# A change to a kernel

A Trainium2 kernel in Tile. Each change is traced through the code before it is run; then its result is given, and at the end why.

## The reference

~~~python
import numpy as np
import jax
import jax.numpy as jnp
def _softmax(x, axis=-1):
    return jax.nn.softmax(x, axis=axis)
def _gelu(x):
    return jax.nn.gelu(x, approximate=True)
def _silu(x):
    return jax.nn.silu(x)
def _sigmoid(x):
    return jax.nn.sigmoid(x)
def _layernorm(x, axis=-1, eps=1e-05):
    m = jnp.mean(x, axis=axis, keepdims=True)
    v = jnp.var(x, axis=axis, keepdims=True)
    return (x - m) / jnp.sqrt(v + eps)
def _scatter_add(tgt, idx, src, axis=0):
    return tgt.at[idx].add(src)
def _segment_sum(src, seg, n):
    return jax.ops.segment_sum(src, seg, n)
kernel_name = 'mk_gnn_preln_d1_gnn_r8_4bba0d'
def setup_inputs(seed: int=0):
    np.random.seed(seed)
    _w = jnp.asarray
    def _rec_inputs():
        import jax
        import jax.numpy as jnp
        _gk = jax.random.key(seed)
        x = -0.000202 + 1 * jax.random.normal(jax.random.fold_in(_gk, 1), (12500, 128), jnp.float32)
        src = jax.random.randint(jax.random.fold_in(_gk, 2), (400000,), 0, 12500, jnp.int32)
        dst = jnp.minimum((12500 * jax.random.uniform(jax.random.fold_in(_gk, 3), (400000,)) ** 2.0).astype(jnp.int32), 99999)
        _o = jnp.argsort(dst, stable=True)
        src = src[_o]
        dst = dst[_o]
        edge_attr_20 = jax.random.uniform(jax.random.fold_in(_gk, 12), (400000, 20), jnp.float32, 0.0, 1)
        edge_weight = jax.random.uniform(jax.random.fold_in(_gk, 13), (400000,), jnp.float32, 0.0, 0.999998)
        return (x, src, dst, edge_attr_20, edge_weight)
    x, src, dst, edge_attr_20, edge_weight = _rec_inputs()
    def _L0_gnn_setup():
        import jax, jax.numpy as jnp
        import numpy as np
        from jax.scipy.special import erf
        N_NODES = 6250
        N_EDGES = 100000
        N_BASIS = 128
        N_RBF = 20
        N_FILT = 128
        def smu(x, alpha=0.01, mu=2.5):
            return ((1 + alpha) * x + (1 - alpha) * x * erf(mu * (1 - alpha) * x)) / 2
        key = jax.random.key(seed)
        ks = jax.random.split(key, 16)
        x = jax.random.normal(ks[0], (N_NODES, N_BASIS), dtype=jnp.float32)
        f_ij = jax.random.uniform(ks[1], (N_EDGES, N_RBF), dtype=jnp.float32)
        rcut_ij = jax.random.uniform(ks[2], (N_EDGES,), dtype=jnp.float32)
        idx_i = jnp.sort(jax.random.randint(ks[3], (N_EDGES,), 0, N_NODES))
        idx_j = jax.random.randint(ks[4], (N_EDGES,), 0, N_NODES)
        s = lambda n: 1.0 / np.sqrt(n)
        W_in2f = jax.random.normal(ks[5], (N_FILT, N_BASIS), dtype=jnp.float32) * s(N_BASIS)
        W_f1 = jax.random.normal(ks[6], (N_FILT, N_RBF), dtype=jnp.float32) * s(N_RBF)
        b_f1 = jnp.zeros((N_FILT,), jnp.float32)
        W_f2 = jax.random.normal(ks[7], (N_FILT, N_FILT), dtype=jnp.float32) * s(N_FILT)
        b_f2 = jnp.zeros((N_FILT,), jnp.float32)
        W_o1 = jax.random.normal(ks[8], (N_BASIS, N_FILT), dtype=jnp.float32) * s(N_FILT)
        b_o1 = jnp.zeros((N_BASIS,), jnp.float32)
        W_o2 = jax.random.normal(ks[9], (N_BASIS, N_BASIS), dtype=jnp.float32) * s(N_BASIS)
        b_o2 = jnp.zeros((N_BASIS,), jnp.float32)
        return dict(x=x, f_ij=f_ij, rcut_ij=rcut_ij, idx_i=idx_i, idx_j=idx_j, W_in2f=W_in2f, W_f1=W_f1, b_f1=b_f1, W_f2=W_f2, b_f2=b_f2, W_o1=W_o1, b_o1=b_o1, W_o2=W_o2, b_o2=b_o2)
    _L0_gnn_all = _L0_gnn_setup()
    _L0_gnn_in = {k: v for k, v in _L0_gnn_all.items() if k in ('W_in2f', 'W_f1', 'b_f1', 'W_f2', 'b_f2', 'W_o1', 'b_o1', 'W_o2', 'b_o2')}
    del _L0_gnn_all
    return {'x': x, 'src': src, 'dst': dst, 'edge_attr_20': edge_attr_20, 'edge_weight': edge_weight, 'L0_gnn_W_in2f': _L0_gnn_in['W_in2f'], 'L0_gnn_W_f1': _L0_gnn_in['W_f1'], 'L0_gnn_b_f1': _L0_gnn_in['b_f1'], 'L0_gnn_W_f2': _L0_gnn_in['W_f2'], 'L0_gnn_b_f2': _L0_gnn_in['b_f2'], 'L0_gnn_W_o1': _L0_gnn_in['W_o1'], 'L0_gnn_b_o1': _L0_gnn_in['b_o1'], 'L0_gnn_W_o2': _L0_gnn_in['W_o2'], 'L0_gnn_b_o2': _L0_gnn_in['b_o2']}
def reference(x, src, dst, edge_attr_20, edge_weight, L0_gnn_W_in2f, L0_gnn_W_f1, L0_gnn_b_f1, L0_gnn_W_f2, L0_gnn_b_f2, L0_gnn_W_o1, L0_gnn_b_o1, L0_gnn_W_o2, L0_gnn_b_o2):
    import jax
    import jax.numpy as jnp
    def _L0_gnn_ref(x, f_ij, rcut_ij, idx_i, idx_j, W_in2f, W_f1, b_f1, W_f2, b_f2, W_o1, b_o1, W_o2, b_o2):
        import jax, jax.numpy as jnp
        import numpy as np
        from jax.scipy.special import erf
        N_NODES = 6250
        N_EDGES = 100000
        N_BASIS = 128
        N_RBF = 20
        N_FILT = 128
        def smu(x, alpha=0.01, mu=2.5):
            return ((1 + alpha) * x + (1 - alpha) * x * erf(mu * (1 - alpha) * x)) / 2
        h = x @ W_in2f.T
        Wij = smu(f_ij @ W_f1.T + b_f1) @ W_f2.T + b_f2
        Wij = Wij * rcut_ij[:, None]
        x_ij = h[idx_j] * Wij
        agg = jax.ops.segment_sum(x_ij, idx_i, num_segments=h.shape[0])
        out = smu(agg @ W_o1.T + b_o1) @ W_o2.T + b_o2
        return out
    h = jnp.maximum(_layernorm(x, axis=-1), 0.0)
    x = x + _L0_gnn_ref(h, edge_attr_20, edge_weight, src, dst, L0_gnn_W_in2f, L0_gnn_W_f1, L0_gnn_b_f1, L0_gnn_W_f2, L0_gnn_b_f2, L0_gnn_W_o1, L0_gnn_b_o1, L0_gnn_W_o2, L0_gnn_b_o2)
    return x
_drawn_inputs = setup_inputs
def setup_inputs(seed=0):
    import zlib
    import numpy as np
    out = dict(_drawn_inputs(seed))
    spreads = {'L0_gnn_b_f1': (0.0, 0.1),
     'L0_gnn_b_f2': (0.0, 0.1),
     'L0_gnn_b_o1': (0.0, 0.1),
     'L0_gnn_b_o2': (0.0, 0.1)}
    factors = {}
    for name, (base, spread) in spreads.items():
        noise = np.random.default_rng([zlib.crc32(name.encode()), seed]).standard_normal(out[name].shape)
        drawn = base * np.exp(spread * noise) if base else spread * noise
        out[name] = jnp.asarray(drawn.astype(out[name].dtype))
    for name, factor in factors.items():
        out[name] = (out[name] * factor).astype(out[name].dtype)
    return out
~~~

## The kernel

This version passes the check below. Parts that the changes do not touch are left out, as marked.

~~~python
import math
from contextlib import ExitStack
import concourse.bass as bass
import concourse.tile as tile
from concourse import mybir
from concourse._compat import with_exitstack
from concourse.masks import make_identity
F32 = mybir.dt.float32
BF = mybir.dt.bfloat16
I32 = mybir.dt.int32
F16 = mybir.dt.float16
AF = mybir.ActivationFunctionType
# ... lines 13 to 15 left out
PSUM = bass.MemoryType.PSUM
P = 128
EPS = 1e-5
ALPHA, MU = 0.01, 2.5
ZS = MU * (1.0 - ALPHA) * math.sqrt(2.0)
GC = (1.0 - ALPHA) / ZS
LIN = ALPHA / GC
SUP = 8
GRP = 4
WIN = 128
PARTS = (59, 59, 59, 59, 48, 37, 27, 27, 16)
SIGMA = 5.8
ROW = P + 1
BIG = 32768.0
ZP = 128
# ... lines 31 to 52 left out
):
    nc = tc.nc
    N, D = x.shape
    R, E = f_t.shape
    NT = E // P
    assert D == P and E % P == 0
    NB = (N + P - 1) // P
# ... lines 60 to 62 left out
    def bin_rows(t, b, n):
        return t[b * P:(b + n) * P, :].rearrange("(b p) f -> p b f", p=P)
    sups = chunks(NT, SUP)
    NS = len(sups)
    eps_of, left = [], NS
# ... lines 68 to 74 left out
    EPOCHS = len(eps_of)
    CAP, ZMIN = [], []
# ... lines 77 to 81 left out
    Q = [c // P for c in CAP]
    ROWS = 2 * max(Q)
    SPAN = [ROWS // q for q in Q]
    assert all(NB * c < 1 << 24 and c < BIG for c in CAP)
    const = ctx.enter_context(tc.tile_pool(name="const", bufs=1))
    dram = ctx.enter_context(tc.tile_pool(name="dram", bufs=1, space=bass.MemoryType.DRAM))
    h_dram = dram.tile([N + WIN, 3 * D], BF, name="h_dram")
    rel_dram = dram.tile([1, E], BF, name="rel_dram")
    bufs = [dram.tile([NB * CAP[k], ROW], F32, name=f"buf{k}") for k in range(EPOCHS)]
# ... lines 91 to 93 left out
    ident = const.tile([P, P], F32, name="ident")
    make_identity(nc, ident)
    eps = const.tile([P, 1], F32, name="eps")
# ... lines 97 to 99 left out
    pcol = const.tile([P, 1], F32, name="pcol")
    nc.gpsimd.iota(pcol, pattern=[[0, 1]], base=0, channel_multiplier=1,
                   allow_small_or_imprecise_dtypes=True)
# ... lines 103 to 107 left out
    nc.vector.tensor_scalar(lift, ident, BIG, None, op0=ALU.mult)
    nc.vector.scalar_tensor_tensor(tri, irow, pcol, lift, op0=ALU.is_gt, op1=ALU.add)
# ... lines 110 to 115 left out
    CH = 4 * P
# ... lines 117 to 121 left out
    hi_b = const.tile([P, NT], BF, name="hi_b")
    lo_b = const.tile([P, NT], BF, name="lo_b")
    w_sb = const.tile([P, NT], F32, name="w_sb")
    base_i = const.tile([1, NS], I32, name="base_i")
    agg = const.tile([P, NB * P], F32, name="agg")
    w_in = const.tile([P, P], F32, name="w_in")
    w_f1 = const.tile([P, P], F32, name="w_f1")
    w_f2 = const.tile([P, P], F32, name="w_f2")
    b2 = const.tile([P, 1], F32, name="b2")
    b2row = const.tile([1, P], F32, name="b2row")
    b1 = const.tile([P, 1], F32, name="b1")
    bz = const.tile([P, 1], F32, name="bz")
    w_o1 = const.tile([P, P], F32, name="w_o1")
    w_o2 = const.tile([P, P], F32, name="w_o2")
    bo2 = const.tile([P, P], F32, name="bo2")
    CB = 2
    zero = const.tile([ZP, CB * max(c - z for c, z in zip(CAP, ZMIN)) * ROW // ZP], F32, name="zero")
    cleans = [(b, n) for b, n in chunks(NB - 1, CB)] + [(NB - 1, 1)]
    def clear(k, c, engine):
        b, n = cleans[c]
        if b == NB - 1:
            m = CAP[k] * ROW // ZP
            rows = bufs[k][b * CAP[k]:(b + 1) * CAP[k], :].rearrange("(p s) r -> p (s r)", p=ZP)
            for o, w in chunks(m, zero.shape[1]):
                engine.dma_start(rows[:, o:o + w], zero[:, :w])
            return None
        m = (CAP[k] - ZMIN[k]) * ROW // ZP
        rows = bufs[k][b * CAP[k]:(b + n) * CAP[k], :].rearrange("(b c) r -> b c r", c=CAP[k])[:, ZMIN[k]:, :]
        return engine.dma_start(rows.rearrange("b (p s) r -> p b (s r)", p=ZP),
                                zero[:, :n * m].rearrange("p (b m) -> p b m", b=n))
    HEAD = 4
    BY = 50
    x_sb = agg.rearrange("p (b d) -> p b d", d=D)
    mv = const.tile([P, NB, 2], F32, name="mv")
    rstd = const.tile([P, NB], F32, name="rstd")
    def stats(pool, b):
        st = pool.tile([P, 6], F32, name="st")
        nc.vector.bn_stats(st, x_sb[:, b, :])
        nc.vector.bn_aggr(mv[:, b, :], st)
    def deviations(a, b):
        nc.scalar.activation(rstd[:, a:b], mv[:, a:b, 1], AF.Sqrt, bias=eps)
        nc.vector.reciprocal(rstd[:, a:b], rstd[:, a:b])
    def rows_of_h(b, n, xn, xt, left, hs, psum):
        def normed():
            for j in range(n):
                nc.vector.tensor_scalar(xn[:, j], x_sb[:, b + j, :], mv[:, b + j, 0:1], rstd[:, b + j:b + j + 1],
                                        op0=ALU.subtract, op1=ALU.mult)
        def turned():
            pt = kept[0] = psum("pt")
            for j in range(n):
                nc.tensor.transpose(pt[:, j, :], xn[:, j], ident)
        def cut():
            nc.scalar.activation(xt[:, :n], kept[0][:, :n], AF.Relu)
        def product():
            ph = kept[0] = psum("ph")
            for j in range(n):
                nc.tensor.matmul(ph[:, j, :], xt[:, j, :], w_in, start=True, stop=True)
        def first_part():
            nc.scalar.activation(hs[:, :n, 0, :], kept[0][:, :n], AF.Copy)
            nc.vector.tensor_sub(left[:, :n], kept[0][:, :n], hs[:, :n, 0, :])
        def other_parts():
            nc.scalar.activation(hs[:, :n, 1, :], left[:, :n], AF.Copy)
            nc.vector.tensor_sub(hs[:, :n, 2, :], left[:, :n], hs[:, :n, 1, :])
            nc.sync.dma_start(h_dram[b * P:(b + n) * P, :].rearrange("(b p) d -> p b d", p=P),
                              hs[:, :n].rearrange("p n k d -> p n (k d)"))
        kept = [None]
        return [normed, turned, cut, product, first_part, other_parts]
    units = [(b, n, P) for b, n in chunks(NB - 1, GRP)] + [(NB - 1, 1, LASTB)]
# ... lines 190 to 192 left out
    def old_rows(unit, xr, queue):
        b, n, rows = unit
        if rows == P:
            queue.dma_start(xr[:, :n, :], bin_rows(x, b, n))
        else:
            queue.dma_start(xr[:rows, 0, :], x[b * P:N, :])
    def with_bias(unit, xr, engine):
        b, n, rows = unit
        engine.tensor_add(xr[:rows, :n], xr[:rows, :n], bo2[:rows].unsqueeze(1).to_broadcast([rows, n, P]))
    def half(unit, po, ge):
        w = width(unit)
        nc.tensor.matmul(po[:, :w], w_o1, agg[:, unit[0] * P:unit[0] * P + w], start=True, stop=True)
        nc.scalar.activation(ge[:, :w], po[:, :w], AF.Gelu, scale=ZS, bias=bz)
    def bent(unit, po, ge, sm):
        w = width(unit)
        nc.vector.scalar_tensor_tensor(sm[:, :w], po[:, :w], LIN, ge[:, :w], op0=ALU.mult, op1=ALU.add)
    def rest(unit, sm, py):
        b, n, rows = unit
        for j in range(n):
            nc.tensor.matmul(py[:rows, j, :], sm[:, j * P:j * P + rows], w_o2, start=True, stop=True)
    def stored(unit, py, xr, ys, queue):
        b, n, rows = unit
        nc.vector.tensor_add(ys[:rows, :n], py[:rows, :n], xr[:rows, :n, :])
        if rows == P:
            queue.dma_start(bin_rows(out, b, n), ys[:, :n])
        else:
            queue.dma_start(out[b * P:N, :], ys[:rows, 0])
    with tc.tile_pool(name="ld", bufs=4) as ld, \
            tc.tile_pool(name="edge", bufs=2) as edge, \
            tc.tile_pool(name="cnt", bufs=3) as cnt, \
            tc.tile_pool(name="msg", bufs=6) as msg, \
            tc.tile_pool(name="row", bufs=4) as rowp, \
            tc.tile_pool(name="ps2", bufs=2, space=PSUM) as ps2, \
            tc.tile_pool(name="ps1", bufs=1, space=PSUM) as ps1, \
            tc.manual_schedule(engines={ET.PE, ET.DVE, ET.Activation, ET.SP}):
        irow_ps = ps1.tile([P, GRP * P], F32, name="irow_ps")[:, 0:P]
# ... lines 229 to 236 stand in the diff
        def bank(name):
            return ps2.tile([P, GRP, P], F32, name="pg")
        def head_of(c):
            a, n = c * CH, min(CH, NT - c * CH)
# ... lines 241 to 250 stand in the diff
            def fetched():
                nc.sync.dma_start(di, dst_col[:, a:a + n])
                nc.sync.dma_start(si, src_col[:, a:a + n])
# ... lines 254 to 259 stand in the diff
                flat = pb.rearrange("p j e -> p (j e)")[:, :m * SUP].rearrange("p (s t) -> p s t", t=SUP)
                nc.tensor.matmul(flat, ones1, base_f[:, :m].unsqueeze(2).to_broadcast([1, m, SUP]),
                                 start=True, stop=True)
            def lowered():
                nc.vector.tensor_sub(rel, rel, kept[0].rearrange("p j e -> p (j e)")[:, :n])
            def turned():
                pd = kept[0] = bank("pd")
                for j, (o, w) in enumerate(cells):
                    nc.tensor.transpose(pd[:w, j, :], rel[:, o:o + w], ident)
            def written():
                w = cells[-1][1]
                whole = len(cells) - (w < P)
                if whole:
                    nc.scalar.activation(rb[:, :whole], kept[0][:, :whole], AF.Copy)
                    nc.sync.dma_start(rel_dram[0, a * P:(a + whole * P) * P].rearrange("(c t e) -> t c e", t=P, e=P),
                                      rb[:, :whole])
                if w < P:
                    nc.scalar.activation(rb[:w, whole], kept[0][:w, whole], AF.Copy)
                    nc.sync.dma_start(rel_dram[0, (a + whole * P) * P:(a + n) * P].rearrange("(t e) -> t e", e=P),
                                      rb[:w, whole])
            def limits():
                nc.vector.tensor_reduce(lh[:, 0, c:c + 1], rel, op=ALU.min, axis=AX.X)
                nc.vector.tensor_reduce(lh[:, 1, c:c + 1], rel, op=ALU.max, axis=AX.X)
            def bounded():
                most = edge.tile([1, 1], F32, name="most")
                nc.vector.tensor_reduce(most, base_f[:, :early], op=ALU.max, axis=AX.X)
# ... lines 286 to 326 stand in the diff
        epoch = [k for k, (a, n) in enumerate(eps_of) for _ in range(n)]
        first = {a * PER: k for k, (a, n) in enumerate(eps_of)}
        loaded, onehot, bins_of, slots, hidden, taken = {}, {}, {}, {}, {}, {}
        def load(s):
            if s >= NS:
                return
            t0, nt = sups[s]
            e0, n = t0 * P, nt * P
# ... lines 335 to 346 stand in the diff
            at = nc.sync.value_load(base_i[0:1, s:s + 1], min_val=0, max_val=N)
            nc.sync.dma_start(hw, h_dram[bass.ds(at, WIN), :])
            loaded[s] += (hw,)
        def pick(s):
            if s >= NS:
                return
            n = sups[s][1] * P
            oh = edge.tile([P, SUP * P], BF, name="oh", bufs=3)
            nc.vector.tensor_scalar(oh[:, :n], loaded[s][1][:, :n], pcol, None, op0=ALU.is_equal)
# ... lines 356 to 361 stand in the diff
            t, n = groups[g]
            po = cnt.tile([P, GRP, NB], F16, name="po")
            nc.vector.tensor_tensor(po[:, :n], irow_ps[:, :NB].unsqueeze(1).to_broadcast([P, n, NB]),
                                    hi_b[:, t:t + n].unsqueeze(2).to_broadcast([P, n, NB]), op=ALU.is_equal)
            co = cnt.tile([P, GRP + 1, NB], F16, name="co")
# ... lines 367 to 373 stand in the diff
                pl, cl, nl = last.pop(0)
                nc.vector.tensor_add(co[:, 0], cl[:, nl - 1], pl[:, nl - 1])
            more = g + 1 in first or g + 1 in (NG, BY)
            for j in range(1, n + more):
                nc.vector.tensor_add(co[:, j], co[:, j - 1], po[:, j - 1])
            last[0] = (po, co, n)
            bins_of[g] = (po, co)
        counts = {}
        def count(g):
            if g >= NG:
                return
            n = groups[g][1]
            po, co = bins_of.pop(g)
            pc = ps1.tile([P, GRP, P], F32, name="pc")[:, :, 0:NB]
            nc.tensor.matmul(pc[:, :n], ones_h, co[:, :n], start=True, stop=False)
            nc.tensor.matmul(pc[:, :n], tri, po[:, :n], start=False, stop=True)
            counts[g] = pc
            if g + 1 == BY:
                pt = ps1.tile([P, GRP * P], F32, name="ph")[:, :NB]
                nc.tensor.matmul(pt, ones_h, co[:, n], start=True, stop=True)
                mm = cnt.tile([P, 2], F32, name="mm")
                nc.vector.tensor_reduce(mm[:, 0:1], pt[:, :NB - 1], op=ALU.max, axis=AX.X)
                nc.vector.tensor_scalar(bad[:, 3:4], mm[:, 0:1], float(ZMIN[0]), None, op0=ALU.is_gt)
            if g + 1 in first or g + 1 == NG:
                k = epoch[g // PER]
                pt = ps1.tile([P, GRP, P], F32, name="ph")[:, 0, :NB]
# ... lines 400 to 402 left out
                nc.vector.tensor_reduce(mm[:, 1:2], pt[:, :NB - 1], op=ALU.min, axis=AX.X)
                i = 4 + 2 * k
                nc.vector.tensor_scalar(bad[:, i:i + 1], mm[:, 0:1], float(CAP[k]), None, op0=ALU.is_gt)
                nc.vector.tensor_scalar(bad[:, i + 1:i + 2], mm[:, 1:2], float(ZMIN[k]), None, op0=ALU.is_lt)
        def read(g):
            if g >= NG:
                return
            n = groups[g][1]
            sl = cnt.tile([P, GRP], F32, name="sl")
            pc = counts.pop(g)
            for j in range(n):
                jk = cnt.tile([P, NB], F32, name="jk")
                nc.scalar.activation(jk, pc[:, j], AF.Relu, bias=nbig, accum_out=sl[:, j:j + 1])
            slots[g] = sl
        def number(g):
            if g >= NG:
                return
            (t, n), k = groups[g], epoch[g // PER]
            t0, hic = begins[k]
            ix = cnt.tile([P, GRP], I32, name="ix", bufs=8)
            nc.vector.scalar_tensor_tensor(ix[:, :n], slots.pop(g)[:, :n], float(CAP[k] - 1), hic[:, t - t0:t - t0 + n],
# ... lines 424 to 426 left out
        def hide(g):
            if g >= NG or g // PER >= SOON:
                return
            n = groups[g][1] * P
            o = g % PER * GRP * P
            pu = ps1.tile([P, GRP * P], F32, name="pu")
            nc.tensor.matmul(pu[:, :n], w_f1, loaded[g // PER][0][:, o:o + n], start=True, stop=True)
            units_of[g] = pu
        def bend(g):
            if g >= NG or g // PER >= SOON:
                return
            n = groups[g][1] * P
            ge = edge.tile([P, GRP * P], F32, name="ge")
            nc.scalar.activation(ge[:, :n], units_of[g][:, :n], AF.Gelu, scale=ZS)
            hidden[g] = ge
        def smooth(g):
            if g >= NG or g // PER >= SOON:
                return
            n = groups[g][1] * P
            sm = edge.tile([P, GRP * P], F32, name="sm")
            nc.vector.scalar_tensor_tensor(sm[:, :n], units_of.pop(g)[:, :n], LIN, hidden[g][:, :n],
                                           op0=ALU.mult, op1=ALU.add)
            hidden[g] = sm
        rows_of = {}
        def gather(g):
            if g >= NG:
                return
            n = groups[g][1] * P
            o = g % PER * GRP * P
            oh, hw = onehot[g // PER], loaded[g // PER][2]
            ph = ps1.tile([P, GRP * P], F32, name="ph")
            for q in range(3):
                nc.tensor.matmul(ph[:, :n], hw[:, q * D:(q + 1) * D], oh[:, o:o + n], start=(q == 0), stop=(q == 2))
            rows_of[g] = ph
        def take(g):
            if g >= NG or g // PER >= SOON:
                return
            n = groups[g][1] * P
            hg = edge.tile([P, GRP * P], F32, name="hg")
            nc.scalar.activation(hg[:, :n], rows_of[g][:, :n], AF.Copy)
            rows_of[g] = hg
        pws = {}
        def weigh(g):
            if g >= NG or g // PER >= SOON:
                return
            n = groups[g][1] * P
            pw = ps1.tile([P, GRP * P], F32, name="pw")
            nc.tensor.matmul(pw[:, :n], w_f2, hidden.pop(g)[:, :n], start=True, stop=True)
            pws[g] = pw
# ... lines 476 to 481 left out
        def ahead_load(g):
            s = g // PER
            t0, nt = sups[s]
# ... lines 485 to 501 left out
        def ahead_weigh(g):
            n = groups[g][1] * P
            pw = ps1.tile([P, GRP * P], F32, name="pw")
            nc.tensor.matmul(pw[:, :n], w_f2, hidden.pop(g)[:, :n], start=True, stop=True)
            pws[g] = pw
        def ahead_keep(g):
            n = groups[g][1] * P
            o = g % PER * GRP * P
            wx = edge.tile([P, GRP * P], F32, name="ge")
            nc.scalar.activation(wx[:, :n], pws.pop(g)[:, :n], AF.Copy)
            nc.sync.dma_start(filters[g // PER - SOON][:, o:o + n], wx[:, :n])
        mixed = {}
        def mix(g):
            if g >= NG:
                return
            n = groups[g][1] * P
            mt = edge.tile([P, GRP * P], F32, name="mt")
            if g // PER >= SOON:
                o = g % PER * GRP * P
                pws[g] = loaded[g // PER][0][:, o:o + n]
            nc.vector.scalar_tensor_tensor(mt[:, :n], pws.pop(g)[:, :n], b2, rows_of.pop(g)[:, :n],
                                           op0=ALU.add, op1=ALU.mult)
            mixed[g] = mt
        def turn(g):
            n = groups[g][1]
            pt = ps1.tile([P, GRP, P], F32, name="pt")
            mt = mixed.pop(g)
            for j in range(n):
                nc.tensor.transpose(pt[:, j, :], mt[:, j * P:(j + 1) * P], ident)
            mixed[g] = pt
        def send(g):
            t, n = groups[g]
            ms = msg.tile([P, GRP, ROW], F32, name="ms")
            nc.vector.tensor_copy(ms[:, :n, P], lo_b[:, t:t + n])
            pt = mixed.pop(g)
            for j in range(n):
                nc.scalar.activation(ms[:, j, 0:P], pt[:, j], AF.Copy, scale=w_sb[:, t + j:t + j + 1])
            k, ix = epoch[g // PER], taken.pop(g)
            for j in range(n):
                i = nc.gpsimd.indirect_dma_start(
                    out=bufs[k][:, :], out_offset=bass.IndirectOffsetOnAxis(ap=ix[:, j:j + 1], axis=0),
# ... lines 543 to 551 left out
        for k in range(EPOCHS):
            cs = list(range(-(-NB // SPAN[k])))
# ... lines 554 to 557 left out
        def fetch(k, c):
# ... lines 559 to 561 left out
            n = min(SPAN[k], NB - b)
            rw = rowp.tile([P, ROWS, ROW], F32, name="rw")
            nc.sync.dma_start(rw[:, :n * Q[k]].rearrange("p (b q) r -> p b (q r)", b=n),
                              bufs[k][b * CAP[k]:(b + n) * CAP[k], :].rearrange("(b p q) r -> p b (q r)", b=n, p=P))
            rows_in[c] = rw
        def choose(k, c):
# ... lines 568 to 570 left out
            m = min(SPAN[k], NB - b) * Q[k]
            se = rowp.tile([P, ROWS, P], F32, name="se", bufs=2)
            nc.vector.tensor_tensor(se[:, :m], irow_ps.unsqueeze(1).to_broadcast([P, m, P]),
                                    rows_in[c][:, :m, P:P + 1].to_broadcast([P, m, P]), op=ALU.is_equal)
            sel[c] = se
        def add(k, b, q):
# ... lines 577 to 584 left out
                             stop=(q == Q[k] - 1))
            if q < Q[k] - 1:
                return
            if i == SPAN[k] - 1 or b == NB - 1:
                rows_in.pop(c), sel.pop(c)
                fetch(k, behind(k, c, AHEAD))
            if g == GRP - 1 or b == NB - 1:
                dst = agg[:, (b - g) * P:(b + 1) * P]
                src = pgs[0][:, :g + 1].rearrange("p b n -> p (b n)")
                if k == 0:
                    nc.vector.tensor_copy(dst, src)
                else:
                    nc.vector.tensor_add(dst, dst, src)
        AHEAD = 4
        def begin(k):
            for c in order_of[k][:AHEAD]:
                fetch(k, c)
        def parts(k, upto):
            nonlocal done
            while done < upto:
# ... lines 605 to 654 stand in the diff
            nc.vector.tensor_scalar(w_o2, w_o2, GC, None, op0=ALU.mult)
            nc.vector.tensor_scalar(bz, b1, ZS, None, op0=ALU.mult)
            nc.vector.tensor_scalar(b1w, onesb, b1, LIN, op0=ALU.mult, op1=ALU.mult)
            pb1 = bank("pb1")[:, 0, :]
            nc.tensor.matmul(pb1, b1w, w_o2, start=True, stop=True)
            nc.vector.tensor_add(bo2, bo2, pb1)
        def named(make, names):
            box = {}
            def run(name, begin):
                if begin:
                    box.update(make())
                box[name]()
            return [lambda name=name, i=i: run(name, i == 0) for i, name in enumerate(names)]
        def old_piece(a, n):
            for b, m in chunks(n, n if a + n < NB else n - 1):
                if a + b < NB - 1:
                    nc.sync.dma_start(x_sb[:, a + b:a + b + m, :], bin_rows(x, a + b, m))
                else:
                    nc.sync.dma_start(x_sb[:LASTB, NB - 1, :], x[(NB - 1) * P:N, :])
        def rows_unit(b, n):
            rw = rowp.tile([P, ROWS, ROW], F32, name="rw")
            four = [rw[:, j * GRP:(j + 1) * GRP, 0:P] for j in range(3)]
            return dict(enumerate(rows_of_h(b, n, *four, parts_tile(), bank)))
# ... lines 678 to 684 stand in the diff
            if loads:
                steps.append(loads.pop(0))
            for f in mine:
# ... lines 688 to 694 stand in the diff
        units_of_rows = [named(lambda b=b, n=n: rows_unit(HEAD + b, n), range(6)) for b, n in chunks(NB - HEAD, GRP)]
        for i in range(0, len(units_of_rows), 2):
            for pair in zip(*units_of_rows[i:i + 2]):
                steps += pair
        steps.append(output_bias)
        steps.append(lambda: nc.vector.memset(fx, 1.0))
        steps.append(lambda: ahead_load(ahead[0]))
        COUNT = len(steps)
# ... lines 703 to 710 stand in the diff
            s = g // PER
# ... lines 712 to 717 stand in the diff
                cleared = 0
            if g < BY:
                while at_first < min(len(cleans) - 1, -(-(g - 5) * (len(cleans) - 1) // (BY - 12))):
                    apart(clear(0, at_first, nc.sync), "filled", "cleared")
                    at_first += 1
            elif k + 1 < EPOCHS:
                past = BY if k == 0 else 0
                upto = min(len(cleans), -(-(i + 1 - past) * len(cleans) // (ng - 4 - past)))
                while cleared < upto:
                    clear(k + 1, cleared, nc.sync)
                    cleared += 1
            if k and i == 0:
                work = [(b, q) for b in range(NB) for q in range(Q[k - 1])]
                done = 0
            if k and i == 1:
                begin(k - 1)
            if k and i == WAIT - 2:
                choose(k - 1, 0)
            lo = hi = 0
            if k and i >= WAIT:
                load_of = [2.5 * (g0 + j in ahead_of) + 2.5 * (g0 + j - 1 in ahead_of) for j in range(WAIT, ng)]
                even = (len(work) + sum(load_of)) / (ng - WAIT)
                def upto_group(j):
                    return len(work) if j == ng else min(len(work), max(0, round(even * (j - WAIT) - sum(load_of[:j - WAIT]))))
# ... lines 742 to 745 left out
            step()
# ... lines 747 to 749 left out
            weigh(g + 1)
# ... lines 751 to 754 left out
            step()
            hide(g + 2)
            bend(g + 2)
# ... lines 758 to 763 left out
            smooth(g + 2)
            if g % PER == 0:
                pick((g + 4) // PER)
            bins(g + 3)
# ... lines 768 to 770 left out
            step()
            assert k == 0 or taken_steps == COUNT
# ... lines 773 to 775 left out
        small = [u for u in units if u[0] >= NB // GRP * GRP]
        row_of, ready, opened, smoothed, summed = [], [], [], [], []
        wanted = small + [u for u in units if u not in small]
        def ask():
            if wanted:
                unit = wanted.pop(0)
                name = ("hg", "mt")[len(wanted) % 2]
                xr = edge.tile([P, GRP * P], F32, name=name).rearrange("p (b d) -> p b d", b=GRP)
# ... lines 784 to 790 left out
        def first_half():
            unit = ready.pop(0)
            po = ps1.tile([P, GRP * P], F32, name=other(0, ("pu", "ph")))
            ge = edge.tile([P, GRP * P], F32, name="ge")
            half(unit, po, ge)
            opened.append((unit, po, ge))
        def between():
            unit, po, ge = opened.pop(0)
            sm = edge.tile([P, GRP * P], F32, name="sm")
            bent(unit, po, ge, sm)
            smoothed.append((unit, sm))
        def second_half():
            unit, sm = smoothed.pop(0)
            py = ps1.tile([P, GRP, P], F32, name=other(1, ("pw", "pt")))
            rest(unit, sm, py)
            summed.append((unit, py))
        def store():
            unit, py = summed.pop(0)
            was, xr = row_of.pop(0)
            assert was == unit
            stored(unit, py, xr, msg.tile([P, GRP, ROW], F32, name="ms")[:, :, 0:P], nc.sync)
            ask()
        for _ in range(4):
            ask()
        for c in order_of[k]:
            for b in range(c * SPAN[k], min(NB, (c + 1) * SPAN[k])):
# ... lines 817 to 838 left out
    with tc.tile_pool(name="fps", bufs=1, space=PSUM) as fps:
# ... lines 840 to 851 left out
    with tc.If(flag > 0):
        with tc.tile_pool(name="gl", bufs=1) as gl, tc.tile_pool(name="gps", bufs=1, space=PSUM) as gps:
# ... lines 854 to 859 left out
            before = gl.tile([P, P], F32, name="before")
            nc.vector.tensor_scalar(before, irow, pcol, None, op0=ALU.is_lt)
            fb = gl.tile([R + 1, P], F32, name="gfb")
            nc.vector.memset(fb, 1.0)
            with tc.For_i(0, NT, 1) as t:
# ... lines 865 to 896 left out
                pw = gps.tile([P, P], F32, name="gpw")
# ... lines 898 to 922 left out
        with tc.tile_pool(name="gfin", bufs=1) as fin, tc.tile_pool(name="gfps", bufs=1, space=PSUM) as fps:
# ... lines 924 to 970 left out
~~~

## The check

Each version is built for the chip and then run in the instruction-level simulator with its race detector on. The run must end, and the outputs must be finite and agree with the reference within bounds. A version can fail by a data race, a semaphore race, a deadlock, NaN or inf, wrong values, a read of memory that it has not written, or a refusal by the build. The simulator fills memory that was never written with NaN and refuses most reads of bytes that still belong to an earlier tile. Tile gives a tile its slot at its first write; tiles of one tag take their slots in the order in which the code first writes them, while other ready work may be reordered; a deadlock over slots is found when the kernel is built.

## Change 1, to the kernel above

~~~diff
--- before.py
+++ after.py
@@ -229,8 +229,9 @@
         nc.vector.tensor_copy(irow_ps, irow)
         NF = 4
         fbufs = [ld.tile([P, SUP * P], F32, name=f"f{i}", bufs=1) for i in range(NF)]
-        def fill(i):
-            nc.vector.memset(fbufs[i], 1.0)
+        def fill(i, engine):
+            engine.memset(fbufs[i], 1.0)
+        FEW = 3 * SUP
         def parts_tile():
             return edge.tile([P, GRP, 3, D], BF, name="hs")
         early = eps_of[0][1] + 3
@@ -241,10 +242,8 @@
             s0, m = a // SUP, (n + SUP - 1) // SUP
             rw = rowp.tile([P, ROWS, ROW], F32, name="rw").rearrange("p q r -> p (q r)")
             di, si, rel = rw[:, 0:n].bitcast(I32), rw[:, CH:CH + n].bitcast(I32), rw[:, 2 * CH:2 * CH + n]
-            if c:
-                rb = parts_tile()[:, :, 0, :]
-            else:
-                rb = edge.tile([P, SUP * P], BF, name="oh", bufs=3)[:, :CH].rearrange("p (j e) -> p j e", e=P)
+            rb = parts_tile()[:, :, 0, :]
+            z = 0 if c else FEW
             base_f = edge.tile([1, CH // SUP], F32, name="base_f")
             cells = [(j * P, min(P, n - j * P)) for j in range((n + P - 1) // P)]
             kept = [None]
@@ -254,6 +253,8 @@
             def based():
                 nc.vector.tensor_copy(base_i[:, s0:s0 + m], di[0:1, 0:n:SUP])
                 nc.vector.tensor_copy(base_f[:, :m], base_i[:, s0:s0 + m])
+                if c == 0:
+                    nc.vector.memset(base_f[:, :FEW // SUP], 0.0)
                 nc.vector.tensor_copy(rel, di)
             def spread():
                 pb = kept[0] = bank("pb")
@@ -286,41 +287,52 @@
                 nc.vector.tensor_scalar(bad[0:1, 2:3], most, float(HEAD * P - WIN), None, op0=ALU.is_gt)
                 nc.vector.tensor_scalar(base_i[:, :early], base_f[:, :early], float(HEAD * P - WIN), None, op0=ALU.min)
             def binned():
-                nc.vector.tensor_scalar(di, si, 7, None, op0=ALU.arith_shift_right)
-                nc.vector.tensor_copy(hi_b[:, a:a + n], di)
+                nc.vector.tensor_scalar(di[:, z:], si[:, z:], 7, None, op0=ALU.arith_shift_right)
+                nc.vector.tensor_copy(hi_b[:, a + z:a + n], di[:, z:])
             def placed():
-                nc.vector.tensor_scalar(di, si, P - 1, None, op0=ALU.bitwise_and)
-                nc.vector.tensor_copy(lo_b[:, a:a + n], di)
+                nc.vector.tensor_scalar(di[:, z:], si[:, z:], P - 1, None, op0=ALU.bitwise_and)
+                nc.vector.tensor_copy(lo_b[:, a + z:a + n], di[:, z:])
             return dict(fetched=fetched, based=based, spread=spread, lowered=lowered, turned=turned, written=written,
                         limits=limits, bounded=bounded, binned=binned, placed=placed)
         one = head_of(0)
+        ds = edge.tile([P, FEW], I32, name="ds", bufs=1)
+        ss = edge.tile([P, FEW], I32, name="ss", bufs=1)
+        dsf = edge.tile([P, FEW], F32, name="dsf", bufs=1)
+        h_first = const.tile([P, 1, 3, D], BF, name="h_first")
+        nc.sync.dma_start(ds, dst_col[:, 0:FEW])
+        nc.scalar.dma_start(x_sb[:, 0:1, :], bin_rows(x, 0, 1))
+        nc.sync.dma_start(ss, src_col[:, 0:FEW])
+        nc.scalar.dma_start(w_in, w_in_t)
+        fill(0, nc.vector)
+        nc.gpsimd.memset(w_f1, 0.0)
+        nc.gpsimd.dma_start(w_f1[0:R, :], w_f1_t)
+        nc.gpsimd.dma_start(w_f1[R:R + 1, :], b_f1)
+        nc.sync.dma_start(fbufs[0][0:R, :], f_t[:, 0:SUP * P])
+        nc.scalar.dma_start(x_sb[:, 1:HEAD, :], bin_rows(x, 1, HEAD - 1))
+        nc.gpsimd.dma_start(w_f2, w_f2_t)
+        nc.gpsimd.dma_start(b2, b_f2.rearrange("o p -> p o"))
         one["fetched"]()
-        nc.scalar.dma_start(x_sb[:, 0:HEAD, :], bin_rows(x, 0, HEAD))
-        nc.scalar.dma_start(w_in, w_in_t)
-        nc.vector.memset(w_f1, 0.0)
-        nc.scalar.dma_start(w_f1[0:R, :], w_f1_t)
-        nc.scalar.dma_start(w_f1[R:R + 1, :], b_f1)
-        nc.scalar.dma_start(w_f2, w_f2_t)
-        nc.scalar.dma_start(b2, b_f2.rearrange("o p -> p o"))
-        nc.scalar.dma_start(w_sb[:, 0:CH], w_col[:, 0:CH])
+        nc.gpsimd.dma_start(w_sb[:, 0:CH], w_col[:, 0:CH])
+        fill(1, nc.gpsimd)
+        nc.gpsimd.memset(zero, 0.0)
+        clear(0, len(cleans) - 1, nc.gpsimd)
+        fill(2, nc.gpsimd)
         zr = edge.tile([P, 3 * D], BF, name="zr", bufs=1)
-        nc.vector.memset(zr, 0.0)
-        nc.scalar.dma_start(h_dram[NB * P:N + WIN, :], zr[:N + WIN - NB * P, :])
-        for i in range(NF):
-            fill(i)
-        nc.vector.memset(zero, 0.0)
-        clear(0, len(cleans) - 1, nc.scalar)
-        spare = const.tile([P, 1], F32, name="spare")
-        nc.scalar.activation(spare, eps, AF.Sqrt)
+        nc.gpsimd.memset(zr, 0.0)
+        nc.gpsimd.dma_start(h_dram[NB * P:N + WIN, :], zr[:N + WIN - NB * P, :])
+        fill(3, nc.gpsimd)
+        spare = const.tile([P, 2], F32, name="spare")
+        nc.scalar.activation(spare[:, 0:1], eps, AF.Sqrt)
         def late_loads():
             nc.vector.memset(x_sb[:, NB - 1, :], 0.0)
-            nc.vector.memset(w_sb[:, CH:CH + 1], 0.0)
-            nc.gpsimd.dma_start(w_sb[:, CH:NT], w_col[:, CH:NT])
-            nc.gpsimd.dma_start(w_o1, w_o1_t)
-            nc.gpsimd.dma_start(w_o2, w_o2_t)
-            nc.gpsimd.dma_start(b1, b_o1.rearrange("o p -> p o"))
-            nc.gpsimd.dma_start(b2row, b_f2)
-            nc.gpsimd.dma_start(bo2, b_o2.to_broadcast([P, P]))
+            nc.sync.dma_start(w_sb[:, CH:NT], w_col[:, CH:NT])
+            nc.sync.dma_start(w_o1, w_o1_t)
+        def later_loads():
+            nc.sync.dma_start(w_o2, w_o2_t)
+            nc.sync.dma_start(b1, b_o1.rearrange("o p -> p o"))
+        def last_loads():
+            nc.sync.dma_start(b2row, b_f2)
+            nc.sync.dma_start(bo2, b_o2.to_broadcast([P, P]))
         groups = [(t0 + a, g) for t0, nt in sups for a, g in chunks(nt, GRP)]
         NG = len(groups)
         PER = SUP // GRP
@@ -335,12 +347,20 @@
             fb = fbufs[s % NF]
             if s >= SOON:
                 nc.sync.dma_start(fb[:, :n], filters[s - SOON][:, :n])
-            elif s > 2:
+            elif s > 0:
                 nc.sync.dma_start(fb[0:R, :n], f_t[:, e0:e0 + n])
+            loaded[s] = (fb,)
+            if s > 3:
+                targets(s)
+        def targets(s):
+            t0, nt = sups[s]
+            e0, n = t0 * P, nt * P
             rb = ld.tile([P, SUP * P], BF, name="rbc")
             nc.sync.dma_start(rb[:, :n], rel_dram[:, e0:e0 + n].to_broadcast([P, n]))
-            loaded[s] = (fb, rb)
-            if s > 2:
+            loaded[s] += (rb,)
+            if s < FEW // SUP:
+                loaded[s] += (h_first.rearrange("p b k d -> p (b k d)"),)
+            else:
                 window(s)
         def window(s):
             hw = ld.tile([P, 3 * D], BF, name="hw")
@@ -356,6 +376,9 @@
             onehot[s] = oh
         last = {}
         begins = {}
+        def tiles_of(k):
+            g = eps_of[k][0] * PER
+            return sum(groups[i][1] for i in range(g, min(g + eps_of[k][1] * PER, NG)))
         def bins(g):
             if g >= NG:
                 return
@@ -367,7 +390,7 @@
             if g in first:
                 k = first[g]
                 nc.vector.memset(co[:, 0], 0.0)
-                m = sum(groups[i][1] for i in range(g, min(g + eps_of[k][1] * PER, NG)))
+                m = FEW if g == 0 else tiles_of(k)
                 begins[k] = (t, cnt.tile([P, max(n for _, n in eps_of) * SUP], F32, name="hic", bufs=2))
                 nc.vector.tensor_scalar(begins[k][1][:, :m], hi_b[:, t:t + m], float(CAP[k]), None, op0=ALU.mult)
             else:
@@ -605,50 +628,82 @@
                 add(k, *work[done])
                 done += 1
         WAIT = 4
-        for s in range(3):
-            nc.sync.dma_start(fbufs[s][0:R, :], f_t[:, s * SUP * P:(s + 1) * SUP * P])
-        one["based"]()
-        one["spread"]()
-        one["bounded"]()
-        one["lowered"]()
-        one["turned"]()
-        one["written"]()
-        for s in range(3):
+        def few_bins():
+            nc.vector.tensor_scalar(ds, ss, 7, None, op0=ALU.arith_shift_right)
+            nc.vector.tensor_copy(hi_b[:, 0:FEW], ds)
+            nc.vector.tensor_scalar(ds, ss, P - 1, None, op0=ALU.bitwise_and)
+            nc.vector.tensor_copy(lo_b[:, 0:FEW], ds)
+        def other_starts():
+            m = tiles_of(0)
+            nc.vector.tensor_scalar(begins[0][1][:, FEW:m], hi_b[:, FEW:m], float(CAP[0]), None, op0=ALU.mult)
+        def spread_group(g):
+            pb = bank("pb")
+            for j in range(GRP):
+                t = g * GRP + j
+                nc.tensor.transpose(pb[:, j, :], dsf[:, t:t + 1].to_broadcast([P, P]), ident)
+            return pb.rearrange("p j e -> p (j e)")
+        def pick_group(g, pb):
+            nc.vector.tensor_scalar(onehot[0][:, g * GRP * P:(g + 1) * GRP * P], pb, pcol, None, op0=ALU.is_equal)
+        def single_bank(name):
+            return ps1.tile([P, GRP, P], F32, name=name)
+        nc.vector.tensor_copy(dsf, ds)
+        pb0 = spread_group(0)
+        pd = ps1.tile([P, GRP * P], F32, name="pw")
+        nc.tensor.transpose(pd[:FEW, 0:P], dsf, ident)
+        stats(edge, 0)
+        few = edge.tile([FEW, P], BF, name="few", bufs=1)
+        nc.scalar.activation(few, pd[:FEW, 0:P], AF.Copy)
+        nc.sync.dma_start(rel_dram[0, 0:FEW * P].rearrange("(t e) -> t e", e=P), few)
+        few_bins()
+        deviations(0, 1)
+        rw = rowp.tile([P, ROWS, ROW], F32, name="rw")
+        normed, turned, shorn, product, first_part, other_parts = rows_of_h(
+            0, 1, *[rw[:, j * GRP:(j + 1) * GRP, 0:P] for j in range(3)], h_first, single_bank)
+        normed()
+        turned()
+        onehot[0] = edge.tile([P, SUP * P], BF, name="oh", bufs=3)
+        pick_group(0, pb0)
+        shorn()
+        loaded[0] = (fbufs[0], None, h_first.rearrange("p b k d -> p (b k d)"))
+        hide(0)
+        nc.vector.tensor_scalar(w_f2, w_f2, GC, None, op0=ALU.mult)
+        for b in range(1, HEAD):
+            stats(edge, b)
+        deviations(1, HEAD)
+        nc.scalar.activation(spare[:, 1:2], eps, AF.Gelu)
+        product()
+        bins(0)
+        for s in (1, 2):
             load(s)
-        nc.vector.tensor_scalar(w_f2, w_f2, GC, None, op0=ALU.mult)
-        for b in range(HEAD):
-            stats(edge, b)
-        deviations(0, HEAD)
-        rw = rowp.tile([P, ROWS, ROW], F32, name="rw")
-        for step in rows_of_h(0, HEAD, *[rw[:, j * GRP:(j + 1) * GRP, 0:P] for j in range(3)], parts_tile(), bank):
-            step()
-        for s in range(3):
-            window(s)
-        late_loads()
-        one["binned"]()
-        bins(0)
-        hide(0)
+        first_part()
         bend(0)
+        other_parts()
         smooth(0)
-        hide(1)
-        bend(1)
-        weigh(0)
+        pb1 = spread_group(1)
         count(0)
         read(0)
-        one["placed"]()
-        pick(0)
         gather(0)
         number(0)
         take(0)
+        weigh(0)
         mix(0)
+        for s in (1, 2):
+            targets(s)
         turn(0)
         send(0)
-        smooth(1)
+        hide(1)
+        bend(1)
+        pick_group(1, pb1)
         bins(1)
         count(1)
+        smooth(1)
         read(1)
         pick(1)
         bins(2)
+        rw = rowp.tile([P, ROWS, ROW], F32, name="rw")
+        heads = rows_of_h(1, HEAD - 1, *[rw[:, j * GRP:(j + 1) * GRP, 0:P] for j in range(3)], parts_tile(), bank)
+        opening = [one["based"], heads[0], one["spread"], heads[1], one["lowered"], heads[2], one["turned"], heads[3],
+                   one["written"], heads[4], one["bounded"], heads[5], one["binned"], other_starts]
         cleared = at_first = done = 0
         work = []
         def output_bias():
@@ -678,7 +733,7 @@
         PIECE = 12
         loads = [lambda a=a, n=n: old_piece(HEAD + a, n) for a, n in chunks(NB - HEAD, PIECE)]
         single = [lambda b=b: stats(edge, b) for b in range(HEAD, NB)]
-        steps = [one["limits"], loads.pop(0)]
+        steps = [one["placed"], loads.pop(0), one["limits"]]
         for c in range(1, NC):
             mine = named(lambda c=c: head_of(c),
                          ("fetched", "based", "spread", "lowered", "turned", "written", "binned", "placed", "limits"))
@@ -688,7 +743,7 @@
                 steps.append(f)
                 if c > 1:
                     steps.append(single.pop(0))
-        steps += loads
+        steps += loads + [late_loads, later_loads, last_loads]
         for i in range(0, len(single), 2):
             steps.append(lambda two=single[i:i + 2]: [f() for f in two])
         steps.append(lambda: deviations(HEAD, NB))
@@ -703,8 +758,13 @@
         taken_steps = slot = 0
         def step():
             nonlocal taken_steps, slot
+            if opening:
+                for _ in range(2):
+                    if opening:
+                        opening.pop(0)()
+                return
             slot += 1
-            while taken_steps < COUNT and taken_steps * 3 * (eps_of[0][1] * PER - 12) < slot * COUNT:
+            while taken_steps < COUNT and taken_steps * 3 * (eps_of[0][1] * PER - 15) < slot * COUNT:
                 steps[taken_steps]()
                 taken_steps += 1
         for g in range(NG):
@@ -712,6 +772,9 @@
             k = epoch[s]
             g0, ng = eps_of[k][0] * PER, min(eps_of[k][1] * PER, NG - eps_of[k][0] * PER)
             i = g - g0
+            if g == 2:
+                assert len(opening) == 2
+                targets(3)
             if g % PER == 0:
                 load(s + 3)
             if i == 0:
~~~

### Trace

1. The hunks, in order.
   - `fill(i, engine)` takes an engine, and `FEW = 3 * SUP = 24` appears.
   - `head_of`: `rb` always comes from tag "hs"; `z = FEW` for chunk 0; `base_f[:, :3]` is zeroed; `binned` and `placed` start at column `z`.
   - Prologue: new tiles `ds`, `ss`, `dsf`, `h_first`; loads move among the sync, scalar and gpsimd queues; `late_loads` splits into three functions on sync.
   - `load`/`targets` split; `bins` writes only 24 columns of `hic` at group 0.
   - New opening: `few_bins`, `other_starts`, `spread_group`, `pick_group`, `single_bank`, and an `opening` list of 14 entries.
   - `steps` starts with `one["placed"]`, a load and `one["limits"]`; the three late functions follow `steps += loads`.
   - `step` drains `opening` first and uses 15 in its pacing; `targets(3)` runs at g == 2.

2. Sizes: N = 12500, NB = 98, LASTB = 84, NT = 3125, NS = 391, PER = 2, CH = 512. Chunk 0 holds tiles 0..511.

3. Is a window of rows 0..127 valid for tiles 0..23? They hold the 3072 smallest `dst`. With `dst = 12500 u²`, 3072 of 400000 edges give u near 0.0077 and `dst` near 0.7. A base of 0 therefore fits, and zeroing `base_f[:, :3]` makes `rel` equal `dst` there. `few` first writes those bytes of `rel_dram`; `one["written"]` later writes the same values, and Tile tracks both writes to the DRAM tile.

4. Does `spread_group` give the target rows? `dsf[:, t:t + 1].to_broadcast([P, P])` has equal columns, so its transpose has `dst` of edge e in column e on every partition. `pick_group` compares that with `pcol`, just as `pick` does from the broadcast DMA. `nc.vector.tensor_copy(dsf, ds)` precedes `few_bins`, which overwrites `ds`. VectorE reads only one PSUM tensor in `pick_group`; `pcol` is in SBUF. Nothing wrong here.

5. Could PSUM slots block in code order? Tag "pg" has two.
   - `pb0` is read by `pick_group(0)` and `pb1` by `pick_group(1)`, both before `opening` runs.
   - Then `spread` takes a slot and `heads[1]` the other; `lowered` and `heads[2]` read them before `one["turned"]` and `heads[3]` need new ones.
   - In ps1, `pd` ("pw") is read into `few` before `weigh(0)`; "pt" is read by `shorn` before `turn(0)`; "ph" is read by `first_part` before `gather(0)`; "pu" of group 0 is read by `smooth(0)` before `hide(1)`.
   
   Every release precedes the next first write. No cycle appears.

6. Pool tags in SBUF. "hs" (two slots) is first written by `one["written"]` and then by `heads[4]`, with DMA readers following each. "oh" (three slots) gets `onehot[0]`, `pick(1)`, `pick(2)`. "rw" (four) gets head 0, the single-bin rows, the three-bin rows, then chunk 1; head 0 ends with `placed` and `limits`, at steps 0 and 2, before chunk 2 needs a slot. These close.

7. Are deferred pieces in time? The printed loop has three `step()` calls per group, each popping two of `opening`.
   - After g = 0 six are gone and after g = 1 twelve, so `assert len(opening) == 2` at g = 2 holds.
   - `written`, `bounded` and `heads[5]` are among the twelve, so `targets(3)` reads written `rel_dram`, a written `base_i`, and rows 0..511 of `h_dram`; bin 0 was sent by `other_parts()` with `hs = h_first`.
   - `binned` and `other_starts` run in the first step at g = 2. `bins(5)` there needs tiles 20..23, from `few_bins`; `bins(6)` at g = 3 needs tile 24 on.
   - `placed` runs in the next step of g = 2, before group 6 is sent.

8. `load(3)` at g = 0 sets only `(fb,)`; `targets(3)` extends it before `pick(3)` at g = 2. `load(4)` calls `targets` itself. For supers 1 and 2, `targets` precedes `pick(1)` and `pick(2)`. All tuples have three entries when index 2 is used.

9. Now the moved loads. `w_sb[:, CH:NT]` is first needed past tile 511, in epoch 1, and the assertion on `COUNT` places every step earlier. `w_o1`, `w_o2`, `b1`, `b2row` and `bo2` precede `output_bias` in `steps`. The removed `w_sb[:, CH:CH + 1]` memset covered a column that the load fills anyway.

10. One line in `late_loads` is not a load: `nc.vector.memset(x_sb[:, NB - 1, :], 0.0)`. It clears all 128 partitions of bin 97, so that rows 84..127 are defined. What stands on either side of it?
   - Before the change, `late_loads()` was called in the prologue, ahead of every entry of `steps`. The later piece then filled rows 0..83.
   - After the change, `steps += loads + [late_loads, later_loads, last_loads]` puts it behind the remaining pieces.
   - With PIECE = 12, `chunks(94, 12)` gives pieces at a = 0, 12, ..., 84, eight in all. One goes in at the start and six with chunks 1..6. The eighth, bins 88..97, is left in `loads`. `old_piece` issues for it `nc.sync.dma_start(x_sb[:LASTB, NB - 1, :], x[(NB - 1) * P:N, :])`.
   - The next step is the memset of the same bytes.

   Tile orders the two as a write after a write, so no race arises: the memset waits for the DMA and then erases x rows 12416..12499. Whatever the exact piece count, the list order puts every `old_piece` ahead of it.

11. Does anything reload bin 97, or read it before the memset? `single` pops nine per chunk for chunks 2..6, 45 in all, so bins 4..48 come earlier. `stats` for bin 97 is in the remainder after `steps += loads + [...]`, and `normed` for it comes later still. So mean 0, variance 0, `rstd` about 316, and normalized rows (0 − 0)·316 = 0. All finite, but `h_dram` rows 12416..12499 become zero.

12. Does that reach the output? Edges with `dst` ≥ 12416 need u above about 0.9966: roughly 0.34 % of 400000, or 1345 edges. Their messages become zero instead of `h[dst] * Wij`. The `src` nodes are random with about 32 edges each, so on the order of 1300 output rows lose one message of about 32. The residual is refetched from `x` by `old_rows`, so it does not hide or repair this. The printed entries of `bad` test counts and limits, not values of `h`, so the fallback under `flag` should not start. The kernel carries `h` as three bf16 parts, near fp32 accuracy, and the lost messages are far larger than that.

13. Weighing. Slots, banks, indices and the staged head close on the printed lines; the full SBUF total cannot be formed, but growth is small. The fault of step 10 is certain on every schedule, since the tracked dependency itself enforces the wrong order. Nothing unwritten is read and nothing becomes non-finite. The forecast is finite outputs that differ from the reference in the rows fed by the last 84 nodes.

Verdict before the run: it gives wrong values (chance of passing: 4 in 100).

### Result

The version gave wrong values.

~~~text
output 0 (12500, 128): relative error 2.075e-02 (under 2e-2 is asked for); farthest at (7689, 94): 2.8818726539611816 for 3.916377067565918
~~~

## Trying a fix

Step 10 found it: the late memset erases bin 97, so messages lose `h`; output 0's 2.075e-02 against 2e-2 and element (7689, 94) fit steps 11 and 12. The clear must precede the last `old_piece`; the prologue supplies that while the loads stay late.

~~~diff
--- before.py
+++ after.py
@@ -324,6 +324,6 @@
         spare = const.tile([P, 2], F32, name="spare")
         nc.scalar.activation(spare[:, 0:1], eps, AF.Sqrt)
+        nc.vector.memset(x_sb[:, NB - 1, :], 0.0)
         def late_loads():
-            nc.vector.memset(x_sb[:, NB - 1, :], 0.0)
             nc.sync.dma_start(w_sb[:, CH:NT], w_col[:, CH:NT])
             nc.sync.dma_start(w_o1, w_o1_t)
~~~

The clear now comes before every `old_piece`, so the last load overwrites rows 0 to 83 of bin 97 and only the padding stays zero. The writes are still tracked, and no tile, step or bank is added, so `COUNT` and the slots keep their values. The left risk is a second fault behind an error only slightly above the bound, since 2.075e-02 could hide a smaller one; the lost messages alone account for that size. Chance of passing: 93 in 100.

The patched version passed the check.

The pass confirms the cause and that the late memset alone kept the version above the bound; the patched version was not run on a chip. The patch cures the fault by restoring the order, and adds no wait that the data does not need. It gives up only the late place of one VectorE clear; the staged opening and the late loads stay. No remaining error is printed, so the pass does not show that the lost messages make up all of 2.075e-02.

## Why change 1 failed

The deciding rule is Tile's: it keeps the written order of two writes to the same bytes, so the later memset wins over the DMA that it waits for. A chip run of the failing version would lose the same messages (not run).

The trace in hindsight. The forecast was right. Step 10 decided it: it took the one non-load line in `late_loads` and compared its place with the last `old_piece`. The counts of steps 10 and 11 hold when recounted; those of step 12 are estimates.

Step 12 rested partly on left-out lines for `bad` and `flag`. The finite mismatch bears out its view that neither the residual nor the fallback hides the loss. The patched version keeps the staged opening and passes, so the check finds no fault in the parts that steps 3 to 9 cover.

To carry over. When a helper of deferred loads is moved later, check what else writes or reads the bytes that each of its lines writes. A memset that also covers bytes which a DMA fills must stay ahead of that DMA; one that covers only the padding need only precede its readers.
